# A change to a kernel

A Trainium2 kernel in raw Bass. Each change is traced through the code before it is run; then its result is given, and at the end why.

## The inputs

From the reference program:

~~~python
kernel_name = 'mk_prb_d1_jaxref_r8_1b20d5'
~~~

The reference program's inputs, by name, type and shape:

~~~text
L0_attn_hidden_states: float32 [1, 1024, 512]
L0_attn_q_weight: float32 [512, 512]
L0_attn_q_scale: float32 [512]
L0_attn_k_weight: float32 [128, 512]
L0_attn_k_scale: float32 [128]
L0_attn_v_weight: float32 [128, 512]
L0_attn_v_scale: float32 [128]
L0_attn_o_weight: float32 [512, 512]
L0_attn_o_scale: float32 [512]
L0_ffn_gate_t: int32 [1792, 512]
L0_ffn_up_t: int32 [1792, 512]
L0_ffn_down_t: int32 [512, 1792]
L0_ffn_gate_s: float32 [1792]
L0_ffn_up_s: float32 [1792]
L0_ffn_down_s: float32 [512]
~~~

## The kernel

This version passes the check below. Parts that the changes do not touch are left out, as marked.

~~~python
from contextlib import ExitStack
import concourse.bass as bass
# ... lines 3 to 9 stand in the diff
AX = mybir.AxisListType
RMAX = bass.bass_isa.ReduceOp.max
P = 128
D = 16
EPS = 1e-5
SMALL = 1e-8
# ... lines 16 to 21 stand in the diff
    HC = H // P
    TT = T // P
    HALF = T // 2
    NH, NKV = wq.shape[1] // D, wk.shape[1] // D
    KV = NKV * D
    REP = NH // NKV
# ... lines 28 to 36 stand in the diff
    SCALE = float(D) ** -0.5
    NG = NKV
    NP = NG // 2
    STEPS = 2 * TT
    FU = 2 * FT
# ... lines 42 to 50 stand in the diff
    assert T_AT % 2 == 0
    assert order.index(("T", 0)) > order.index(("A", UNITS - 1)) and len(PROJ) == 6
    assert sum(kind == "F" for kind, _ in order) == FU and sum(kind == "A" for kind, _ in order) == 2 * UNITS
    VY = PROJ.index(V_) % 2
    NORM = [(t, 0, T) for t in range(QT - 1)] + [(QT - 1, 0, HALF), (QT - 1, HALF, HALF)]
    NU = len(NORM)
    O_INVERT, O_NORM, O_SPLIT = [15, 19, 23, 27], [17, 21, 25, 29], [18, 22, 26, 30]
    FILL = 4
    FILLS = [(i, f, part) for i in range(FILL) for f in range(FT) for part in range(2)]
    D_OUT = [20, 24, 28]
# ... lines 61 to 66 stand in the diff
        return gp, s // STEPS, s % STEPS // TT, s % TT
    with ExitStack() as ctx:
        def sb(name, shape, dt):
            return ctx.enter_context(nc.sbuf_tensor(name, shape, dt))
        def sem(name):
            return ctx.enter_context(nc.semaphore(name))
        ps = ctx.enter_context(nc.psum_tensor("ps", [P, 8, 512], F32))
        def bank_pair(r):
            return ps[:, 2 * r:2 * r + 2, :].rearrange("p b n -> p (b n)")
        ident = sb("ident", [P, P], F32)
        ones = sb("ones", [P, P], F32)
# ... lines 78 to 86 left out
        wt = room1[:, 0:HC * NQKV].rearrange("p (c n) -> p c n", c=HC)
        wot = room1[:, HC * NQKV:].rearrange("p (c n) -> p c n", c=HC)
# ... lines 89 to 91 left out
        probs = room2[:, :].rearrange("p (b r n) -> p b r n", b=2, r=REP)
# ... lines 93 to 102 left out
        cqk = sb("cqk", [P, QT + 1], F32)
# ... lines 104 to 116 left out
        xin = hlo[:, :, :].rearrange("p f n -> p (f n)").bitcast(F32)[:, 0:TT * H].rearrange("p (i n) -> p i n", i=TT)
        y = sb("y", [P, 2, T], F32)
# ... lines 119 to 137 stand in the diff
        wo_loaded = sem("wo_loaded")
        vec_loaded = sem("vec_loaded")
        consts_ready = sem("consts_ready")
        kones_ready = sem("kones_ready")
        eps_ready = sem("eps_ready")
        pool_step = sem("pool_step")
# ... lines 144 to 150 left out
        sign_ready = sem("sign_ready")
        mag_ready = sem("mag_ready")
# ... lines 153 to 158 stand in the diff
        y_ready = sem("y_ready")
# ... lines 160 to 167 stand in the diff
        vext_ready = sem("vext_ready")
        vcur_ready = sem("vcur_ready")
        wf_loaded = [sem(f"wf_loaded{i}") for i in range(2)]
        wd_loaded = sem("wd_loaded")
        gate_ready = sem("gate_ready")
# ... lines 173 to 175 left out
        h_ready = sem("h_ready")
        hhi_ready = sem("hhi_ready")
        hlo_ready = sem("hlo_ready")
        q_loaded = [[sem(f"q_loaded{a}{b}") for b in range(2)] for a in range(2)]
        kA_loaded = [sem(f"kA_loaded{a}") for a in range(2)]
        kB_loaded = [sem(f"kB_loaded{a}") for a in range(2)]
        shift_loaded = [[sem(f"shift_loaded{a}{b}") for b in range(2)] for a in range(2)]
# ... lines 183 to 189 stand in the diff
        scores_free = sem("scores_free")
        probs_free = sem("probs_free")
        pv_free = sem("pv_free")
# ... lines 193 to 212 left out
        def normalize_io(eng, u):
# ... lines 214 to 221 left out
            eng.dma_start(y[:, t % 2, c0:c0 + n], heads[:, 0, :, c0:c0 + n]).then_inc(num_loaded[u], 16)
            eng.wait_ge(rsum_ready, u + 1)
            rec = r_scratch[t * HPT:(t + 1) * HPT, c0:c0 + n]
            eng.dma_start(rec.rearrange("h (b n) -> h b n", b=D), rsum[:, u, 0:n // D]).then_inc(rsum_stored[u], 16)
            eng.wait_ge(rsum_stored[u], 16)
# ... lines 227 to 257 stand in the diff
                sp.sem_inc(osb_free[b], 16)
            for i in range(TT):
                sp.dma_start(xin[:, i, :], x_v[i]).then_inc(x_loaded[i], 16)
# ... lines 261 to 263 left out
            sp.dma_start(wot[:, :, :], wo.rearrange("(c p) o -> p c o", p=P)).then_inc(wo_loaded, 16)
            splits = 0
            for what in PROJ:
# ... lines 267 to 284 stand in the diff
                            for hf in range(2):
                                load_queries(g, g, hf)
            sp.wait_ge(q_stored, 48 * QT)
            load_shift(0, 0, 0)
            def half_ended(gp, s, last):
                _, par, hf, _ = at(gp, s - 1)
                v = gp * 4 + s // TT - 1
                g = gp * 2 + par
                if not last:
                    sp.wait_ge(scores_ready, (v + 1) * REP * TT)
# ... lines 295 to 319 left out
        def _(pool):
# ... lines 321 to 327 left out
            nc.gpsimd.memset(ident[:, :], 0.0).then_inc(pool_step, 1)
            pool.wait_ge(pool_step, 1)
            nc.gpsimd.affine_select(out=ident[:, :], in_=ident[:, :], compare_op=ALU.not_equal, fill=1.0, base=0,
                                    pattern=[[-1, P]], channel_multiplier=1).then_inc(consts_ready, 1)
# ... lines 332 to 337 stand in the diff
            def hidden_low(w):
                f, hf = w // 2, w % 2
                pool.wait_ge(hhi_ready, w + 1)
                nc.gpsimd.tensor_tensor(hlo[:, f, hf * HALF:(hf + 1) * HALF], hb[:, w % 2, :],
                                        hhi[:, f, hf * HALF:(hf + 1) * HALF], ALU.subtract).then_inc(hlo_ready, 1)
            for kind, w in order:
# ... lines 344 to 353 left out
                    pool.dma_start(wd[:, :, :], down.rearrange("(f p) h -> p f h", p=P)).then_inc(wd_loaded, 16)
                if w >= 1:
                    hidden_low(w - 1)
            hidden_low(FU - 1)
            pool.wait_ge(vext_ready, 1)
            for g in range(2):
                nc.gpsimd.tensor_copy(vcur[:, g, :, :], vext[:, :, g, :]).then_inc(vcur_ready, 1)
            with pool.Fori(1, NP) as gp:
                for par in range(2):
                    g = gp * 2 + par
                    pool.wait_ge(probs_free, 2 + STEPS * (g - 1))
                    nc.gpsimd.tensor_copy(vcur[:, par, :, :],
                                          vext[:, :, bass.ds(g, 1), :].rearrange("p k g d -> p k (g d)")).then_inc(vcur_ready, 1)
            for u in range(QT - 1):
                normalize_io(pool, u)
            for i in range(TT):
# ... lines 370 to 377 left out
        def _(act):
# ... lines 379 to 407 left out
            for kind, n in order:
# ... lines 409 to 419 left out
                elif kind == "V":
                    act.wait_ge(vscale_ready, 1)
                    act.wait_ge(consts_ready, 3)
                    nc.scalar.activation(vext[:, :, :, 0:D].rearrange("p k g d -> p (k g) d"),
                                         y[:, VY, :].rearrange("p (m d) -> p m d", d=D), ACT.Copy,
                                         scale=vg[:, 3:4]).then_inc(vext_ready, 1)
# ... lines 426 to 439 stand in the diff
                        hidden_high(n - 1)
                    act.wait_ge(gate_ready, n + 1)
                    if n == 0:
                        act.wait_ge(factors_ready, 1)
                    if n >= 2:
                        act.wait_ge(gt_ready, n - 1)
                    nc.scalar.activation(th[:, n % 2, :], ps[:, 4 + 2 * (n % 2), :], ACT.Tanh,
# ... lines 447 to 465 stand in the diff
                nc.scalar.copy(oparts[:, t, 0, c0:c0 + n], y[:, t % 2, c0:c0 + n]).then_inc(o_hi, 1)
            act.wait_ge(up_ready, FU)
# ... lines 468 to 481 left out
                o_high(u)
# ... lines 483 to 489 stand in the diff
                ln += 1
# ... lines 491 to 531 left out
            steps = 0
            def step(ins):
                nonlocal steps
# ... lines 535 to 543 stand in the diff
            nc.vector.tensor_reduce(gain[:, 0:1], usc[:, :], AX.X, ALU.max, apply_absolute_value=True).then_inc(gain_ready, 1)
            step(nc.vector.tensor_scalar(gsc[:, :], gsc[:, :], 0.5, None, ALU.mult))
            dve.wait_ge(gmax_ready, 1)
            step(nc.vector.tensor_scalar(gain[:, 2:3], gain[:, 1:2], 8.0, 1e-30, ALU.mult, ALU.max))
            step(nc.vector.reciprocal(gain[:, 3:4], gain[:, 2:3]))
# ... lines 549 to 557 stand in the diff
                mask, repl, less = gb[:, 0:n_], ga[:, 0:n_], gr[:, 0:n_]
                nc.vector.tensor_scalar(repl, v_, 0.0, HUGE, ALU.is_gt, ALU.mult).then_inc(guard_step, 1)
                nc.vector.tensor_scalar(less, v_, 0.0, HUGE, ALU.is_lt, ALU.mult).then_inc(guard_step, 1)
                nc.vector.tensor_scalar(mask, v_, 0.0, 0.0, ALU.mult, ALU.not_equal).then_inc(guard_step, 1)
# ... lines 562 to 566 left out
            def row_max(n, hf, idx):
# ... lines 568 to 593 stand in the diff
                                            ALU.mult).then_inc(y_ready, 1)
                elif kind == "S" and n == 0:
                    dve.wait_ge(sums_ready, 1)
                    step(nc.vector.tensor_scalar(cqk[:, :], ps[:, 7, 0:QT + 1], 1.0 / H, SMALL, ALU.mult, ALU.max))
# ... lines 598 to 606 stand in the diff
                    if n == 0:
                        dve.wait_ge(factors_ready, 3)
# ... lines 609 to 615 left out
                                                apply_absolute_value=True).then_inc(vmax_ready, 1)
# ... lines 617 to 626 stand in the diff
                    nc.vector.scalar_tensor_tensor(out=gt[:, n % 2, :], in0=th[:, n % 2, :], scalar=1.0,
                                                   in1=ps[:, 4 + 2 * (n % 2), :], op0=ALU.add,
                                                   op1=ALU.mult).then_inc(gt_ready, 1)
# ... lines 630 to 636 left out
                elif kind == "V":
                    dve.wait_ge(vred_ready, 1)
                    step(nc.vector.tensor_scalar(vg[:, 2:3], vg[:, 1:2], TINY, 1.0 / VTOP, ALU.max, ALU.mult))
                    nc.vector.reciprocal(vg[:, 3:4], vg[:, 2:3]).then_inc(vscale_ready, 1)
                    nc.vector.tensor_scalar(sob[:, :], sob[:, :], vg[:, 2:3], None, ALU.mult).then_inc(vscale_ready, 1)
# ... lines 642 to 658 stand in the diff
                nc.vector.reciprocal(rsum[:, u, 0:n], rsum[:, u, 0:n]).then_inc(rsum_ready, 1)
            def normalize_output(u):
                t, c0, n = NORM[u]
# ... lines 662 to 706 left out
        def _(pe):
# ... lines 708 to 715 left out
            def sum_magnitudes(part):
                pe.wait_ge(mag_ready, part + 1)
                if part == 0:
                    pe.wait_ge(consts_ready, 2)
                    for col in range(QT + 1):
                        nc.tensor.matmul(ps[:, 7, col:col + 1], mags[:, col * P:(col + 1) * P], ones[:, 0:1],
# ... lines 722 to 729 stand in the diff
                pe.wait_ge(xlo_ready, TT)
                if n >= 2:
                    pe.wait_ge(y_ready, n - 1)
# ... lines 733 to 739 left out
                else:
                    c0 = NH * D if what == K_ else what * P
                    for hf in range(2):
                        for c in range(HC):
                            for xs in (xhi, xlo):
                                mm = nc.tensor.matmul(ps[:, 2 * (n % 2) + hf, :], sgn[:, c, c0:c0 + P],
                                                      xs[:, c, hf * HALF:(hf + 1) * HALF],
                                                      start=(c == 0 and xs is xhi), stop=(c == HC - 1 and xs is xlo))
                mm.then_inc(proj_ready, 1)
            def feed_forward(w):
                f, hf = w // 2, w % 2
# ... lines 751 to 761 stand in the diff
                            mm = nc.tensor.matmul(ps[:, 4 + 2 * (w % 2) + z, :], wf[:, f % 2, z, c * P:(c + 1) * P],
# ... lines 763 to 856 stand in the diff
            for s in range(2 * STEPS - 1):
# ... lines 858 to 879 left out
def kernel(L0_attn_hidden_states, L0_attn_q_weight, L0_attn_q_scale, L0_attn_k_weight, L0_attn_k_scale,
# ... lines 881 to 885 left out
    _, T, H = L0_attn_hidden_states.shape
    FT = L0_ffn_gate_t.shape[0] // P
# ... lines 888 to 905 left out
    NH = arrays["wq"].shape[1] // D
    NKV = arrays["wk"].shape[1] // D
# ... lines 908 to 915 stand in the diff
    r = run_bass_kernel_spmd(nc, [arrays], core_ids=[0])
    return r.results[0]["out"].reshape(1, T, H)
~~~

## The check

Each version is built for the chip and then run in the instruction-level simulator with its race detector on. The run must end, and the outputs must be finite and agree with the reference within bounds. A version can fail by a data race, a semaphore race, a deadlock, NaN or inf, wrong values, a read of memory that it has not written, or a refusal by the build. The simulator fills memory that was never written with NaN and refuses most reads of bytes that still belong to an earlier tile.

## Change 1, to the kernel above

~~~diff
--- before.py
+++ after.py
@@ -3,7 +3,7 @@
 from concourse import mybir
 F32 = mybir.dt.float32
 F16 = mybir.dt.float16
-BF16 = mybir.dt.bfloat16
+I32 = mybir.dt.int32
 U8 = mybir.dt.uint8
 ALU = mybir.AluOpType
 ACT = mybir.ActivationFunctionType
@@ -16,6 +16,10 @@
 HUGE = 1e6
 VTOP = 16384.0
 TINY = 1e-30
+EXPONENT = 0x7F800000
+POW_MIN, POW_MAX = 2.0 ** -126, 2.0 ** 126
+Q_GAIN = 16.0
+LIFT = 16384.0
 def layer_kernel(nc, x, wq, wk, wv, wo, sq, sk, sv, so, gate, up, down, sg, su, sd, out,
                  q_scratch, k_scratch, o_scratch, r_scratch):
     T, H = x.shape
@@ -28,9 +32,10 @@
     FT = gate.shape[0]
     QT = NH * D // P
     HPT = P // D
-    TERMS = 6
+    TERMS = 3
     KROWS = TERMS * D
-    SROWS = KROWS + 3
+    SROWS = KROWS + 2
+    HI = P // 2
     LN = TT // 2
     UNITS = REP * HALF // P
     NQKV = (NH + 2 * NKV) * D
@@ -42,9 +47,9 @@
     assert KV == P and HC * P == H and QT * P == NH * D and TT % 4 == 0
     K_, V_ = "k", "v"
     PROJ = [K_, 0, V_] + list(range(1, QT))
-    order = ("F0 P0 S0 S1 E0 P1 P2 E1 G0 X0 Y0 F1 G1 F2 E2 X1 P3 F3 Y1 G2 F4 E3 V2 G3 P4 E4 P5 F5 X3 F6 Y3 "
-             "F7 G4 E5 F8 X4 F9 A0 Y4 F10 G5 F11 F12 A1 A2 F13 A3 X5 F14 A4 A5 F15 A6 A7 F16 A8 A9 F17 A10 "
-             "A11 F18 A12 A13 F19 A14 A15 F20 A16 A17 Y5 F21 A18 A19 F22 T0 A20 A21 F23 A22 A23 F24 A24 "
+    order = ("F0 P0 S0 Z0 E0 P1 Z1 G0 Z2 X0 P2 E1 Z3 F1 G1 X1 F2 E2 P3 F3 G2 F4 E3 V2 G3 P4 E4 X3 P5 F5 F6 "
+             "F7 G4 E5 X4 F8 F9 S1 A0 F10 G5 X5 F11 F12 A1 A2 F13 A3 F14 A4 A5 F15 A6 A7 F16 A8 A9 F17 A10 "
+             "A11 F18 A12 A13 F19 A14 A15 F20 A16 A17 F21 A18 A19 F22 T0 A20 A21 F23 A22 A23 F24 A24 "
              "A25 F25 A26 A27 F26 A28 A29 F27 A30 A31 ")
     order = [(step[0], int(step[1:])) for step in order.split()]
     T_AT = [n for kind, n in order[:order.index(("T", 0))] if kind == "F"][-1]
@@ -61,6 +66,20 @@
     tail = "O0 C0 O1 C1 O2 C2 O3 D4 D5 O4 O5 D6 O6 D7 O7"
     tail = [(step[0], int(step[1:])) for step in tail.split()]
     T_STEP = 1
+    BLOCK = TT * REP
+    ROUND = [0, 2, 1, 3]
+    def key_tile(r, j):
+        return (j + (TT // 2) * (r >= REP // 2)) % TT
+    def entry(j, i):
+        e = j * REP + i
+        e += j > T_STEP
+        return e
+    def score_bank(e):
+        return 4 + e % 3
+    T_ENTRY = (T_STEP + 1) * REP
+    assert (BLOCK + 1) % 3 == 0
+    def exps_before(e):
+        return e - 2 if e - 3 < T_ENTRY else max(e - 3, T_ENTRY)
     def at(gp, s):
         gp = gp + s // (2 * STEPS)
         s = s % (2 * STEPS)
@@ -119,19 +138,30 @@
         ga = sb("ga", [P, T], F32)
         gr = sb("gr", [P, T], F32)
         gb = sb("gb", [P, T], U8)
-        parts = sb("parts", [P, 3, T], BF16)
-        res = parts[:, :, :].rearrange("p a n -> p (a n)").bitcast(F32).rearrange("p (b n) -> p b n", b=3)
-        qst = sb("qst", [P, 2, 2, REP, HALF], BF16)
-        mags = qst[:, :, :, :, :].rearrange("p a b h n -> p (a b h n)").bitcast(F32)[:, 0:NQKV + H]
-        kA = sb("kA", [P, 2, T], BF16)
-        kB = sb("kB", [P, 2, T], BF16)
+        parts = sb("parts", [P, 2, 2, T], F16)
+        res = parts[:, :, :, :].rearrange("p b a n -> p (b a n)").bitcast(F32).rearrange("p (b n) -> p b n", b=4)
+        qst = sb("qst", [P, 2, 2, REP, HALF], F16)
+        mags = qst[:, :, :, :, :].rearrange("p a b h n -> p (a b h n)").bitcast(F32)[:, 0:NQKV]
+        kA = sb("kA", [P, 2, HALF], F16)
+        kB = sb("kB", [P, 2, HALF], F16)
+        pick = sb("pick", [P, QT, P], F32)
+        own = sb("own", [P, HPT], F32)
+        power = sb("power", [P, QT + 1], F32)
+        k_down = sb("k_down", [P, 1], F32)
+        both = sb("both", [P, QT], F32)
+        head_max = sb("head_max", [QT, HPT], F32)
+        head_diag = sb("head_diag", [QT, QT, HPT], F32)
+        gam = sb("gam", [P, NH], F32)
+        own_gam = sb("own_gam", [P, QT, HPT], F32)
+        q_div = sb("q_div", [P, QT], F32)
+        q_up = sb("q_up", [P, QT], F32)
         vext = sb("vext", [P, TT, NKV, 2 * D], F32)
         vcur = sb("vcur", [P, 2, TT, 2 * D], F32)
         scrap = vcur[:, :, :, :].rearrange("p g k d -> p (g k d)")
         osb = sb("osb", [P, 2, HALF], F32)
+        omags = osb[:, 0, :]
         nmx = sb("nmx", [P, 2, UNITS], F32)
-        shr = sb("shr", [UNITS, P], F32)
-        shp = sb("shp", [UNITS, 2, 3, P], BF16)
+        shp = sb("shp", [UNITS, 2, 2, P], F16)
         rsum = sb("rsum", [P, QT + 1, T // D], F32)
         x_loaded = [sem(f"x_loaded{i}") for i in range(TT)]
         qkv_loaded = sem("qkv_loaded")
@@ -153,6 +183,14 @@
         sums_ready = sem("sums_ready")
         factor_step = sem("factor_step")
         factors_ready = sem("factors_ready")
+        pick_ready = sem("pick_ready")
+        power_ready = sem("power_ready")
+        both_ready = sem("both_ready")
+        product_ready = sem("product_ready")
+        productT_ready = sem("productT_ready")
+        diag_ready = sem("diag_ready")
+        spread_ready = sem("spread_ready")
+        out_factors_ready = sem("out_factors_ready")
         gain_ready = sem("gain_ready")
         gmax_ready = sem("gmax_ready")
         proj_ready = sem("proj_ready")
@@ -160,8 +198,6 @@
         guard_step = sem("guard_step")
         guarded = sem("guarded")
         hi_ready = sem("hi_ready")
-        rest_ready = sem("rest_ready")
-        mid_ready = sem("mid_ready")
         split_done = sem("split_done")
         k_stored = sem("k_stored")
         q_stored = sem("q_stored")
@@ -183,7 +219,6 @@
         rows_ready = sem("rows_ready")
         rows_free = sem("rows_free")
         maxT_ready = sem("maxT_ready")
-        maxT_free = sem("maxT_free")
         shift_step = sem("shift_step")
         shift_ready = sem("shift_ready")
         scores_ready = sem("scores_ready")
@@ -227,31 +262,34 @@
             if t >= 1:
                 eng.wait_ge(normed, t)
             eng.dma_start(ga[:, c0:c0 + n], rec.unsqueeze(1).to_broadcast([HPT, D, n])).then_inc(rec_loaded[u], 16)
+        def rescale(n):
+            return k_down[:, 0:1] if PROJ[n] == K_ else q_up[:, PROJ[n]:PROJ[n] + 1]
         x_v = x.rearrange("(i p) h -> i p h", p=P)
         block = ctx.enter_context(nc.Block())
         @block.sync
         def _(sp):
             def load_queries(g, par, hf):
                 src = q_scratch[bass.ds(g * REP, REP), :, :, hf * HALF:(hf + 1) * HALF]
-                row = 0
-                for n in (3, 2, 1):
-                    sp.dma_start(qst[row:row + n * D, par, hf],
-                                 src[:, 3 - n:3].rearrange("h t d n -> (t d) h n")).then_inc(q_loaded[par][hf], 16)
-                    row += n * D
+                for low in (0, HI):
+                    sp.dma_start(qst[low:low + KROWS, par, hf],
+                                 src.rearrange("h t d n -> (t d) h n")).then_inc(q_loaded[par][hf], 16)
             def load_keys(buf, loaded, g, par):
-                sp.dma_start(buf[0:KROWS, par, :],
-                             k_scratch[bass.ds(g, 1)].rearrange("g t d n -> (g t d) n")).then_inc(loaded[par], 16)
+                src = k_scratch[bass.ds(g, 1)].rearrange("g t d n -> (g t d) n")
+                for b in range(2):
+                    sp.dma_start(buf[b * HI:b * HI + KROWS, par, :],
+                                 src[:, b * HALF:(b + 1) * HALF]).then_inc(loaded[par], 16)
             def load_shift(v, par, hf):
                 sp.wait_ge(shift_ready, v + 1)
-                for part in range(3):
-                    dst = qst[KROWS + part:KROWS + part + 1, par, hf].rearrange("p h n -> p (h n)")
-                    sp.dma_start(dst, shp[:, hf, part, :]).then_inc(shift_loaded[par][hf], 16)
+                for low in (0, HI):
+                    for part in range(2):
+                        row = low + KROWS + part
+                        dst = qst[row:row + 1, par, hf].rearrange("p h n -> p (h n)")
+                        sp.dma_start(dst, shp[:, hf, part, :]).then_inc(shift_loaded[par][hf], 16)
             def load_weights(w_, c0):
                 sp.dma_start(wt[:, :, c0:c0 + w_.shape[1]],
                              w_.rearrange("(c p) o -> p c o", p=P)).then_inc(qkv_loaded, 16)
             sp.sem_inc(rows_free, 2)
-            sp.sem_inc(maxT_free, 1)
-            sp.sem_inc(scores_free, 2)
+            sp.sem_inc(scores_free, 3)
             sp.sem_inc(probs_free, 2)
             sp.sem_inc(pv_free, 2)
             for b in range(2):
@@ -267,18 +305,19 @@
                 if what == V_:
                     continue
                 splits += 1
-                sp.wait_ge(mid_ready, splits)
                 sp.wait_ge(split_done, splits)
                 if what == K_:
-                    for term, part in enumerate([0, 1, 2, 0, 1, 0]):
-                        sp.dma_start(k_scratch[:, term], parts[:, part, :]).then_inc(k_stored, 16)
+                    for term, part in enumerate([0, 0, 1]):
+                        sp.dma_start(k_scratch[:, term], parts[:, (splits - 1) % 2, part, :]).then_inc(k_stored, 16)
                     sp.wait_ge(k_stored, 16 * TERMS)
+                    sp.wait_ge(kones_ready, 2)
                     for par in range(2):
                         load_keys(kA, kA_loaded, par, par)
                         load_keys(kB, kB_loaded, par, par)
                 else:
-                    for part in range(3):
-                        sp.dma_start(q_scratch[what * HPT:(what + 1) * HPT, 2 - part], parts[:, part, :]).then_inc(q_stored, 16)
+                    for term, part in enumerate([0, 1, 0]):
+                        sp.dma_start(q_scratch[what * HPT:(what + 1) * HPT, term],
+                                     parts[:, (splits - 1) % 2, part, :]).then_inc(q_stored, 16)
                     if what == 0:
                         sp.wait_ge(q_stored, 48)
                         for g in range(2):
@@ -332,6 +371,17 @@
             nc.gpsimd.memset(ones[:, :], 1.0).then_inc(consts_ready, 1)
             load_ffn(0)
             load_ffn(1)
+            nc.gpsimd.memset(pick[:, :, :], 0.0).then_inc(pool_step, 1)
+            nc.gpsimd.memset(own[:, :], 1.0).then_inc(pool_step, 1)
+            pool.wait_ge(pool_step, 3)
+            nc.gpsimd.affine_select(out=pick[:, :, :], in_=pick[:, :, :], compare_op=ALU.not_equal, fill=1.0, base=0,
+                                    pattern=[[-D, 2 * QT], [0, REP], [-1, D]],
+                                    channel_multiplier=1).then_inc(pick_ready, 1)
+            nc.gpsimd.affine_select(out=own[:, :], in_=own[:, :], compare_op=ALU.is_ge, fill=0.0, base=0,
+                                    pattern=[[-D, HPT]], channel_multiplier=1).then_inc(pool_step, 1)
+            pool.wait_ge(pool_step, 4)
+            nc.gpsimd.affine_select(out=own[:, :], in_=own[:, :], compare_op=ALU.is_ge, fill=0.0, base=D - 1,
+                                    pattern=[[D, HPT]], channel_multiplier=-1).then_inc(pick_ready, 1)
             nc.gpsimd.memset(vext[:, :, :, :], 1.0).then_inc(consts_ready, 1)
             pool.wait_ge(gain_ready, 1)
             nc.gpsimd.partition_all_reduce(gain[:, 1:2], gain[:, 0:1], P, RMAX).then_inc(gmax_ready, 1)
@@ -426,14 +476,13 @@
                 elif kind == "X":
                     splits += 1
                     act.wait_ge(guarded, n + 1)
-                    if splits == 2:
+                    act.wait_ge(out_factors_ready, 1 if PROJ[n] == K_ else 2)
+                    if splits == 3:
                         act.wait_ge(k_stored, 16 * TERMS)
-                    elif splits > 2:
-                        act.wait_ge(q_stored, 48 * (splits - 2))
-                    nc.scalar.copy(parts[:, 0, :], y[:, n % 2, :]).then_inc(hi_ready, 1)
-                elif kind == "Y":
-                    act.wait_ge(rest_ready, splits)
-                    nc.scalar.copy(parts[:, 1, :], gr[:, :]).then_inc(mid_ready, 1)
+                    elif splits > 3:
+                        act.wait_ge(q_stored, 48 * (splits - 3))
+                    nc.scalar.activation(parts[:, (splits - 1) % 2, 0, :], y[:, n % 2, :], ACT.Copy,
+                                         scale=rescale(n)).then_inc(hi_ready, 1)
                 elif kind == "F":
                     f = n // 2
                     if n >= 1:
@@ -447,19 +496,19 @@
                                          scale=gsc[:, f:f + 1]).then_inc(th_ready, 1)
             hidden_high(FU - 1)
             def exps(gp, s):
-                _, _, _, kt = at(gp, s)
+                gp_, par, hf, j = at(gp, s)
                 step = gp * (2 * STEPS) + s
                 act.wait_ge(probs_free, step + 1)
-                for r in range(REP):
-                    act.wait_ge(scores_ready, step * REP + r + 1)
-                    nc.scalar.activation(probs[:, s % 2, r, :], ps[:, 4 + r % 2, :], ACT.Exp,
-                                         scale=SCALE).then_inc(scores_free, 1)
+                for i, r in enumerate(ROUND):
+                    act.wait_ge(scores_ready, step * REP + i + 1)
+                    nc.scalar.activation(probs[:, s % 2, r, :], ps[:, score_bank(entry(j, i)), :], ACT.Exp,
+                                         scale=gam[:, bass.ds(gp_ * (2 * REP) + par * REP + r, 1)]).then_inc(scores_free, 1)
             def take_output(gp, s):
                 _, par, hf, _ = at(gp, s - 1)
                 v = gp * 4 + s // TT - 1
                 act.wait_ge(probs_free, (v + 1) * TT + 2)
                 act.wait_ge(osb_free[hf], 16 * (gp * 2 + par + 1))
-                nc.scalar.copy(osb[:, hf, :], ps[:, 6 + hf, :]).then_inc(pv_free, 1)
+                nc.scalar.copy(osb[:, hf, :], ps[:, 7, :]).then_inc(pv_free, 1)
             def o_high(u):
                 t, c0, n = NORM[u]
                 act.wait_ge(normed, u + 1)
@@ -483,7 +532,8 @@
         @block.vector
         def _(dve):
             nc.vector.memset(eps[:, :], EPS).then_inc(eps_ready, 1)
-            nc.vector.memset(kB[KROWS:P, :, :], 1.0).then_inc(kones_ready, 1)
+            for low in (P // 4, 3 * P // 4):
+                nc.vector.memset(kB[low:low + P // 4, :, :], LIFT).then_inc(kones_ready, 1)
             ln = 0
             def ln_result(ins):
                 nonlocal ln
@@ -535,9 +585,8 @@
                 steps += 1
                 ins.then_inc(factor_step, 1)
                 dve.wait_ge(factor_step, steps)
-            def magnitudes(w_, c0):
-                n = w_.shape[2]
-                nc.vector.tensor_reduce(mags[:, c0:c0 + n], w_.rearrange("p c n -> p n c"), AX.X, ALU.add,
+            def magnitudes(sums, w_):
+                nc.vector.tensor_reduce(sums, w_.rearrange("p c n -> p n c"), AX.X, ALU.add,
                                         apply_absolute_value=True).then_inc(mag_ready, 1)
             dve.wait_ge(vec_loaded, 16 * 7)
             step(nc.vector.tensor_tensor(usc[:, :], usc[:, :], gsc[:, :], ALU.mult))
@@ -549,9 +598,7 @@
             step(nc.vector.tensor_scalar(usc[:, :], usc[:, :], gain[:, 3:4], 0.5, ALU.mult, ALU.mult))
             nc.vector.tensor_scalar(dsb[:, :], dsb[:, :], gain[:, 2:3], None, ALU.mult).then_inc(factors_ready, 1)
             dve.wait_ge(qkv_loaded, 48)
-            magnitudes(wt, 0)
-            dve.wait_ge(wo_loaded, 16)
-            magnitudes(wot, NQKV)
+            magnitudes(mags, wt)
             guards = 0
             def guard(v_, n_):
                 nonlocal guards
@@ -568,26 +615,19 @@
                 dve.wait_ge(rows_ready, n + 1)
                 nc.vector.tensor_reduce(nmx[:, hf, idx:idx + 1], bank_pair(idx % 2), AX.X, ALU.max,
                                         negate=True).then_inc(rows_free, 1)
-            def split_max(v, hf, stage):
-                maxT = ps[0:UNITS, 6 + hf, 0:P]
-                if stage == 0:
-                    dve.wait_ge(maxT_ready, v + 1)
-                    nc.vector.tensor_copy(shp[:, hf, 0, :], maxT).then_inc(shift_step, 1)
-                elif stage == 1:
-                    dve.wait_ge(shift_step, 2 * v + 1)
-                    nc.vector.tensor_tensor(shr[:, :], maxT, shp[:, hf, 0, :], ALU.subtract).then_inc(maxT_free, 1)
-                elif stage == 2:
-                    dve.wait_ge(maxT_free, v + 2)
-                    nc.vector.tensor_copy(shp[:, hf, 1, :], shr[:, :]).then_inc(shift_step, 1)
-                else:
-                    dve.wait_ge(shift_step, 2 * v + 2)
-                    nc.vector.tensor_tensor(shp[:, hf, 2, :], shr[:, :], shp[:, hf, 1, :], ALU.subtract).then_inc(shift_ready, 1)
+            def split_max(v, hf, first=False):
+                maxT = ps[0:UNITS, 6 if first else score_bank(T_ENTRY), 0:P]
+                dve.wait_ge(maxT_ready, v + 1)
+                nc.vector.tensor_scalar(shp[:, hf, 0, :], maxT, 1.0 / LIFT, None, ALU.mult).then_inc(shift_step, 1)
+                dve.wait_ge(shift_step, v + 1)
+                nc.vector.scalar_tensor_tensor(out=shp[:, hf, 1, :], in0=maxT, scalar=1.0 / LIFT, in1=shp[:, hf, 0, :],
+                                               op0=ALU.mult, op1=ALU.subtract).then_inc(shift_ready, 1)
             splits = 0
             for kind, n in order:
                 if kind == "E" and PROJ[n] == V_:
                     dve.wait_ge(proj_ready, n + 1)
                     dve.wait_ge(factors_ready, 3)
-                    dve.wait_ge(mid_ready, splits)
+                    dve.wait_ge(hi_ready, splits)
                     nc.vector.tensor_tensor(y[:, n % 2, :].rearrange("p (k m) -> p k m", m=KV),
                                             bank_pair(n % 2).rearrange("p (k m) -> p k m", m=KV),
                                             svb[:, :].unsqueeze(1).to_broadcast([P, TT, KV]),
@@ -598,9 +638,42 @@
                     nc.vector.tensor_tensor(cqk[:, :], cqk[:, :], scqk[:, :], ALU.mult).then_inc(factors_ready, 1)
                     step(nc.vector.tensor_scalar(ga[:, 0:KV], ps[:, 7, KV:2 * KV], 1.0 / H, SMALL, ALU.mult, ALU.max))
                     nc.vector.tensor_tensor(svb[:, :], ga[:, 0:KV], svb[:, :], ALU.mult).then_inc(factors_ready, 1)
+                elif kind == "Z" and n == 0:
+                    step(nc.vector.tensor_scalar(power[:, :].bitcast(I32), cqk[:, :].bitcast(I32), EXPONENT, None,
+                                                 ALU.bitwise_and))
+                    nc.vector.tensor_scalar(power[:, :], power[:, :], POW_MIN, POW_MAX, ALU.max, ALU.min).then_inc(power_ready, 1)
+                    dve.wait_ge(power_ready, 1)
+                    nc.vector.reciprocal(k_down[:, :], power[:, QT:QT + 1]).then_inc(out_factors_ready, 1)
+                elif kind == "Z" and n == 1:
+                    dve.wait_ge(both_ready, 1)
+                    step(nc.vector.tensor_tensor(both[:, :], power[:, 0:QT], ps[:, 7, 2 * KV:2 * KV + QT], ALU.mult))
+                    nc.vector.tensor_scalar(both[:, :], both[:, :], POW_MIN, POW_MAX, ALU.max,
+                                            ALU.min).then_inc(product_ready, 1)
+                elif kind == "Z" and n == 2:
+                    dve.wait_ge(productT_ready, 1)
+                    step(nc.vector.tensor_reduce(head_max[:, :],
+                                                 ps[0:QT, 7, 3 * KV:4 * KV].rearrange("t (h d) -> t h d", d=D), AX.X, ALU.max))
+                    nc.vector.tensor_tensor(head_diag[:, :, :], head_max[:, :].unsqueeze(1).to_broadcast([QT, QT, HPT]),
+                                            ident[0:QT, 0:QT].unsqueeze(2).to_broadcast([QT, QT, HPT]),
+                                            ALU.mult).then_inc(diag_ready, 1)
+                elif kind == "Z":
+                    dve.wait_ge(spread_ready, 1)
+                    dve.wait_ge(pick_ready, 2)
+                    spread = ps[:, 7, 2 * KV + QT:2 * KV + QT + NH]
+                    nc.vector.tensor_scalar(gam[:, :], spread, SCALE / Q_GAIN, None, ALU.mult).then_inc(factor_step, 1)
+                    steps += 1
+                    step(nc.vector.tensor_tensor(own_gam[:, :, :], spread.rearrange("p (t h) -> p t h", h=HPT),
+                                                 own[:, :].unsqueeze(1).to_broadcast([P, QT, HPT]), ALU.mult))
+                    step(nc.vector.tensor_reduce(q_div[:, :], own_gam[:, :, :], AX.X, ALU.add))
+                    step(nc.vector.reciprocal(q_div[:, :], q_div[:, :]))
+                    nc.vector.scalar_tensor_tensor(out=q_up[:, :], in0=ps[:, 7, 2 * KV:2 * KV + QT], scalar=Q_GAIN,
+                                                   in1=q_div[:, :], op0=ALU.mult,
+                                                   op1=ALU.mult).then_inc(out_factors_ready, 1)
                 elif kind == "S":
+                    dve.wait_ge(wo_loaded, 16)
+                    magnitudes(omags, wot)
                     dve.wait_ge(sums_ready, 2)
-                    step(nc.vector.tensor_scalar(scrap, ps[:, 6, :], 1.0 / H, SMALL, ALU.mult, ALU.max))
+                    step(nc.vector.tensor_scalar(scrap, ps[:, 0, :], 1.0 / H, SMALL, ALU.mult, ALU.max))
                     nc.vector.tensor_tensor(sob[:, :], scrap, sob[:, :], ALU.mult).then_inc(factors_ready, 1)
                 elif kind == "G":
                     dve.wait_ge(y_ready, n + 1)
@@ -617,10 +690,9 @@
                 elif kind == "X":
                     splits += 1
                     dve.wait_ge(hi_ready, splits)
-                    nc.vector.tensor_tensor(gr[:, :], y[:, n % 2, :], parts[:, 0, :], ALU.subtract).then_inc(rest_ready, 1)
-                elif kind == "Y":
-                    dve.wait_ge(mid_ready, splits)
-                    nc.vector.tensor_tensor(parts[:, 2, :], gr[:, :], parts[:, 1, :], ALU.subtract).then_inc(split_done, 1)
+                    nc.vector.scalar_tensor_tensor(out=parts[:, (splits - 1) % 2, 1, :], in0=y[:, n % 2, :], scalar=rescale(n),
+                                                   in1=parts[:, (splits - 1) % 2, 0, :], op0=ALU.mult,
+                                                   op1=ALU.subtract).then_inc(split_done, 1)
                 elif kind == "F":
                     f, hf = n // 2, n % 2
                     dve.wait_ge(th_ready, n + 1)
@@ -642,17 +714,17 @@
                 elif kind == "A":
                     row_max(n, n // UNITS, n % UNITS)
                 elif kind == "T":
-                    for stage in range(4):
-                        split_max(0, 0, stage)
+                    split_max(0, 0, True)
             def step_rows(gp, s, last):
-                gp_, par, hf, kt = at(gp, s)
-                if not (last and (par == 1 or s == 2 * STEPS)):
-                    ga_ = gp_ * 2 + par + 1
-                    for j in range(2):
-                        idx = 2 * kt + j
-                        row_max(ga_ * (2 * UNITS) + hf * UNITS + idx, hf, idx)
-                if T_STEP < kt <= T_STEP + 4 and not (last and s >= STEPS + TT):
-                    split_max(gp * 4 + s // TT + 1, 1 - hf, kt - T_STEP - 1)
+                gp_, par, hf, j = at(gp, s)
+                with_rows = not (last and (par == 1 or s == 2 * STEPS))
+                ga_ = gp_ * 2 + par + 1
+                if with_rows:
+                    row_max(ga_ * (2 * UNITS) + hf * UNITS + 2 * j, hf, 2 * j)
+                if j == T_STEP + 1 and not (last and s >= STEPS + TT):
+                    split_max(gp * 4 + s // TT + 1, 1 - hf)
+                if with_rows:
+                    row_max(ga_ * (2 * UNITS) + hf * UNITS + 2 * j + 1, hf, 2 * j + 1)
             def invert(u):
                 dve.wait_ge(sums_loaded[u], 16)
                 n = NORM[u][2] // D
@@ -722,8 +794,25 @@
                                          start=True, stop=True)
                     mm = nc.tensor.matmul(ps[:, 7, KV:2 * KV], ones[:, :], mags[:, NH * D + KV:NQKV], start=True, stop=True)
                 else:
-                    mm = nc.tensor.matmul(ps[:, 6, :], ones[:, :], mags[:, NQKV:], start=True, stop=True)
+                    pe.wait_ge(y_ready, len(PROJ))
+                    mm = nc.tensor.matmul(ps[:, 0, :], ones[:, :], omags, start=True, stop=True)
                 mm.then_inc(sums_ready, 1)
+            def head_factors(stage):
+                if stage == 0:
+                    pe.wait_ge(pick_ready, 1)
+                    pe.wait_ge(power_ready, 1)
+                    for t in range(QT):
+                        mm = nc.tensor.matmul(ps[:, 7, 2 * KV + t:2 * KV + t + 1], pick[:, t, :], power[:, QT:QT + 1],
+                                              start=True, stop=True)
+                    mm.then_inc(both_ready, 1)
+                elif stage == 1:
+                    pe.wait_ge(product_ready, 1)
+                    nc.tensor.transpose(ps[0:QT, 7, 3 * KV:4 * KV], both[:, :], ident[:, :]).then_inc(productT_ready, 1)
+                elif stage == 2:
+                    pe.wait_ge(diag_ready, 1)
+                    nc.tensor.matmul(ps[:, 7, 2 * KV + QT:2 * KV + QT + NH], ones[0:QT, :],
+                                     head_diag[:, :, :].rearrange("q t h -> q (t h)"), start=True,
+                                     stop=True).then_inc(spread_ready, 1)
             def project(n):
                 what = PROJ[n]
                 pe.wait_ge(sign_ready, 1 if n == 0 else 2)
@@ -751,11 +840,12 @@
                 pe.wait_ge(wf_loaded[f % 2], 32 * (f // 2 + 1))
                 pe.wait_ge(xlo_ready, LN if w == 0 else TT)
                 if w == 1:
-                    pe.wait_ge(factors_ready, 4)
+                    pe.wait_ge(factors_ready, 3)
+                    pe.wait_ge(out_factors_ready, 2)
                 elif w >= 2:
                     pe.wait_ge(h_ready, w - 1)
                 if w == T_AT + 1:
-                    pe.wait_ge(maxT_free, 2)
+                    pe.wait_ge(shift_ready, 1)
                 for z, ready in ((0, gate_ready), (1, up_ready)):
                     for c in range(HC):
                         for xs in (xhi, xlo):
@@ -763,94 +853,111 @@
                                                   xs[:, c, hf * HALF:(hf + 1) * HALF],
                                                   start=(c == 0 and xs is xhi), stop=(c == HC - 1 and xs is xlo))
                     mm.then_inc(ready, 1)
+            def half_rows(par, hf, idx, b):
+                head, qt = idx // (HALF // P), idx % (HALF // P)
+                low = b * HI
+                return nc.tensor.matmul(ps[:, 2 * (idx % 2) + b, :],
+                                        qst[low:low + KROWS, par, hf, head, qt * P:(qt + 1) * P],
+                                        kA[low:low + KROWS, par, :], start=True, stop=True)
             def rows(n, par, hf, idx):
-                head, qt = idx // (HALF // P), idx % (HALF // P)
                 pe.wait_ge(rows_free, n + 1)
-                for b in range(2):
-                    mm = nc.tensor.matmul(ps[:, 2 * (idx % 2) + b, :], qst[0:KROWS, par, hf, head, qt * P:(qt + 1) * P],
-                                          kA[0:KROWS, par, b * HALF:(b + 1) * HALF], start=True, stop=True)
-                mm.then_inc(rows_ready, 1)
-            def transpose_max(v, hf):
+                half_rows(par, hf, idx, 0)
+                half_rows(par, hf, idx, 1).then_inc(rows_ready, 1)
+            def transpose_max(v, hf, bank):
                 pe.wait_ge(rows_free, 2 + (v + 1) * UNITS)
-                pe.wait_ge(maxT_free, v + 1)
-                nc.tensor.transpose(ps[0:UNITS, 6 + hf, 0:P], nmx[:, hf, :], ident[:, :]).then_inc(maxT_ready, 1)
+                nc.tensor.transpose(ps[0:UNITS, bank, 0:P], nmx[:, hf, :], ident[:, :]).then_inc(maxT_ready, 1)
             for kind, n in order:
                 if kind == "P":
                     project(n)
                 elif kind == "S":
                     sum_magnitudes(n)
+                elif kind == "Z":
+                    head_factors(n)
                 elif kind == "F":
                     feed_forward(n)
                 elif kind == "A":
                     if n == 0:
-                        pe.wait_ge(y_ready, len(PROJ))
-                        pe.wait_ge(kA_loaded[0], 16)
+                        pe.wait_ge(factors_ready, 4)
+                        pe.wait_ge(kA_loaded[0], 32)
                     if n % UNITS == 0:
-                        pe.wait_ge(q_loaded[0][n // UNITS], 48)
+                        pe.wait_ge(q_loaded[0][n // UNITS], 32)
                     rows(n, 0, n // UNITS, n % UNITS)
                 elif kind == "T":
                     pe.wait_ge(h_ready, T_AT)
-                    transpose_max(0, 0)
+                    transpose_max(0, 0, 6)
             def down_proj(i, f, part):
                 if f == 0 and part == 0:
                     if i < 4:
                         pe.wait_ge(wd_loaded, 16)
                         pe.wait_ge(rows_free, 2 + NG * 2 * UNITS)
-                    elif i < 6:
-                        pe.wait_ge(scores_free, 2 + NG * STEPS * REP)
+                    elif i < 7:
+                        pe.wait_ge(scores_free, 3 + NG * STEPS * REP)
                     else:
-                        pe.wait_ge(pv_free, 2 * NG + i - 5)
+                        pe.wait_ge(pv_free, 2 + 2 * NG)
                 mm = nc.tensor.matmul(ps[:, i, :], (hhi, hlo)[part][:, f, i * P:(i + 1) * P], wd[:, f, :],
                                       start=(f == 0 and part == 0), stop=(f == FT - 1 and part == 1))
                 if f == FT - 1 and part == 1:
                     mm.then_inc(down_ready, 1)
-            def scores(gp, s, last):
-                gp_, par, hf, kt = at(gp, s)
-                step_ = gp * (2 * STEPS) + s
-                if kt == 0:
-                    pe.wait_ge(q_loaded[par][hf], 48 * (gp_ + 1))
-                    pe.wait_ge(shift_loaded[par][hf], 48 * (gp_ + 1))
+            def scores(gp, s, last, opening=False):
+                gp_, par, hf, j = at(gp, s)
+                block_ = gp * 4 + s // TT
+                if j == 0:
+                    pe.wait_ge(q_loaded[par][hf], 32 * (gp_ + 1))
+                    pe.wait_ge(shift_loaded[par][hf], 64 * (gp_ + 1))
                     if hf == 0:
-                        pe.wait_ge(kB_loaded[par], 16 * (gp_ + 1))
+                        pe.wait_ge(kB_loaded[par], 32 * (gp_ + 1))
                 with_rows = not (last and par == 1)
-                if with_rows and kt == 0:
-                    pe.wait_ge(q_loaded[1 - par][hf], 48 * (gp_ + par + 1))
+                if with_rows and j == 0:
+                    pe.wait_ge(q_loaded[1 - par][hf], 32 * (gp_ + par + 1))
                     if hf == 0:
-                        pe.wait_ge(kA_loaded[1 - par], 16 * (gp_ + par + 1))
+                        pe.wait_ge(kA_loaded[1 - par], 32 * (gp_ + par + 1))
                 if not with_rows:
                     fill = list(range(len(FILLS) * (s - STEPS) // STEPS, len(FILLS) * (s - STEPS + 1) // STEPS))
-                for r in range(REP):
-                    pe.wait_ge(scores_free, step_ * REP + r + 1)
-                    nc.tensor.matmul(ps[:, 4 + r % 2, :], kB[0:SROWS, par, kt * P:(kt + 1) * P],
-                                     qst[0:SROWS, par, hf, r, :], start=True, stop=True).then_inc(scores_ready, 1)
-                    if r == 0 and with_rows:
-                        for idx in (2 * kt, 2 * kt + 1):
-                            rows((gp_ * 2 + par + 1) * (2 * UNITS) + hf * UNITS + idx, 1 - par, hf, idx)
-                    elif r == 0:
+                transposes = not (last and s >= STEPS + TT)
+                for i, r in enumerate(ROUND):
+                    kt = key_tile(r, j)
+                    half = kt // (TT // 2)
+                    low = half * HI
+                    e = entry(j, i)
+                    pe.wait_ge(scores_free, block_ * BLOCK + exps_before(e) + 3)
+                    if e - 3 == T_ENTRY and transposes:
+                        pe.wait_ge(shift_ready, block_ + 2)
+                    if opening and i == 2:
+                        pe.wait_ge(h_ready, FU)
+                    nc.tensor.matmul(ps[:, score_bank(e), :],
+                                     kB[low:low + SROWS, par, kt % (TT // 2) * P:(kt % (TT // 2) + 1) * P],
+                                     qst[low:low + SROWS, par, hf, r, :], start=True, stop=True).then_inc(scores_ready, 1)
+                    if with_rows:
+                        idx = 2 * j + i // 2
+                        n = (gp_ * 2 + par + 1) * (2 * UNITS) + hf * UNITS + idx
+                        if i % 2 == 0:
+                            pe.wait_ge(rows_free, n + 1)
+                        mm = half_rows(1 - par, hf, idx, 1 - half)
+                        if i % 2 == 1:
+                            mm.then_inc(rows_ready, 1)
+                    elif i == 0:
                         for n in fill:
                             down_proj(*FILLS[n])
-                    elif r == 2 and s > 0:
+                    if i == 2 and not opening:
                         times_values(gp, s - 1)
-                if kt == T_STEP and not (last and s >= STEPS + TT):
+                if j == T_STEP and transposes:
+                    pe.wait_ge(scores_free, block_ * BLOCK + exps_before(T_ENTRY) + 3)
+                    transpose_max(block_ + 1, 1 - hf, score_bank(T_ENTRY))
+            def times_values(gp, s):
+                gp_, par, hf, j = at(gp, s)
+                step_ = gp * (2 * STEPS) + s
+                if j == 0:
                     pe.wait_ge(pv_free, gp * 4 + s // TT + 2)
-                    transpose_max(gp * 4 + s // TT + 1, 1 - hf)
-            def times_values(gp, s):
-                gp_, par, hf, kt = at(gp, s)
-                step_ = gp * (2 * STEPS) + s
-                if kt == 0:
-                    pe.wait_ge(pv_free, gp * 4 + s // TT + 1)
-                    pe.wait_ge(maxT_free, gp * 4 + s // TT + 2)
                     if hf == 0:
                         pe.wait_ge(vcur_ready, gp * 2 + par + 1)
-                pe.wait_ge(scores_free, 2 + (step_ + 1) * REP)
+                pe.wait_ge(scores_free, 3 + (step_ + 1) * REP)
                 for r in range(REP):
-                    mm = nc.tensor.matmul(ps[32 * r:32 * r + 32, 6 + hf, :], vcur[:, par, kt, :], probs[:, s % 2, r, :],
-                                          start=(kt == 0), stop=(kt == TT - 1))
+                    mm = nc.tensor.matmul(ps[32 * r:32 * r + 32, 7, :], vcur[:, par, key_tile(r, j), :], probs[:, s % 2, r, :],
+                                          start=(j == 0), stop=(j == TT - 1))
                 mm.then_inc(probs_free, 1)
             pe.wait_ge(h_ready, FU - 1)
-            pe.wait_ge(kones_ready, 1)
-            scores(0, 0, False)
-            pe.wait_ge(h_ready, FU)
+            pe.wait_ge(kones_ready, 2)
+            scores(0, 0, False, opening=True)
             with pe.Fori(0, NP - 1) as gp:
                 for s in range(2 * STEPS):
                     scores(gp, s + 1, False)
@@ -908,8 +1015,8 @@
     nc = bacc.Bacc("TRN2", target_bir_lowering=False, num_devices=1)
     args = [nc.dram_tensor(n, arrays[n].shape, mybir.dt.from_np(arrays[n].dtype), kind="ExternalInput").ap() for n in _INS]
     args.append(nc.dram_tensor("out", (T, H), F32, kind="ExternalOutput").ap())
-    args.append(nc.dram_tensor("q_scratch", (NH, 3, D, T), BF16, kind="Internal").ap())
-    args.append(nc.dram_tensor("k_scratch", (NKV, 6, D, T), BF16, kind="Internal").ap())
+    args.append(nc.dram_tensor("q_scratch", (NH, 3, D, T), F16, kind="Internal").ap())
+    args.append(nc.dram_tensor("k_scratch", (NKV, 3, D, T), F16, kind="Internal").ap())
     args.append(nc.dram_tensor("o_scratch", (NH * 2 * D, T), F32, kind="Internal").ap())
     args.append(nc.dram_tensor("r_scratch", (NH, T), F32, kind="Internal").ap())
     layer_kernel(nc, *args)
~~~

### Trace

1. The diff, in order.
- Constants: BF16 goes; I32, EXPONENT, POW limits, Q_GAIN and LIFT come.
- TERMS is 3, KROWS 48, SROWS 50, HI 64. `order` loses Y and gains Z0-Z3; S1 moves after F9. `entry`, `score_bank` and `exps_before` are new.
- Buffers: `parts` becomes fp16 in two slots, `kA`/`kB` are halved, `pick`...`q_up` are new, `omags` aliases `osb`, `shr` is dropped.
- Semaphores: eight added; `rest_ready`, `mid_ready`, `maxT_free` removed.
- SP: queries and keys loaded at partitions 0 and 64; shift loads doubled.
- Pool: `pick` and `own` masks. ACT: scaled fp16 split, exps scaled by `gam`, output taken from bank 7.
- DVE: Z stages, a two-part shift. PE: `head_factors`, scores in banks 4-6, values in bank 7, rows interleaved.
- DRAM scratch becomes fp16.

2. Sizes. KV == P gives NKV 8. Six projections give QT 4, NH 32, REP 4. The 512-wide banks fit T 1024, H 512, TT 8, HALF 512. UNITS is 16, STEPS 16, FU 28. `mags` needs 768 floats of the 4096 in `qst`; `res` is 4 x 512 floats from 8192 bytes of `parts`. `kA`, `kB` and the shift buffers shrink about as much as `parts` and `pick` grow.

3. Z chain and bank 7. S0 leaves columns 0-4 and 128-255. DVE reads both before `power_ready`, the second read being waited for by `step`. PE Z0 then writes columns 256-259, Z1 writes 384-511 after `product_ready`, Z2 writes 260-291 after `diag_ready`. Each follows the preceding DVE read. Does `start=True` destroy columns 256-259, read again in Z3? The Trainium skill's PSUM page says it clears bits, not data, so they survive. F1 uses banks 6 and 7, and waits `out_factors_ready` 2, posted by the last bank 7 reader.

4. Z order for deadlock. PE: F0 P0 S0 Z0 P1 Z1 Z2 P2 F1. DVE: F0 S0 Z0 Z1 G0 Z2 X0 Z3 F1. Z1 on PE needs DVE Z1, which needs PE's Z0. Z2 needs G0, which needs E0. X0 needs ACT X0, which needs `guarded` 1 and `out_factors_ready` 1 from Z0. No cycle.

5. Arithmetic. `pick` is 1 where p = 16a + d, for column (a, rep, d): 8 x 4 x 16 = 512 columns, so the key power is spread to each query channel. `head_diag` summed by `ones[0:QT, :]` gives head_max[t, h] on every partition. q is multiplied by 16 * kpow / headmax, k divided by kpow, `gam` is headmax * SCALE / 16: the product is restored. Query terms [0,1,0] against key terms [0,0,1] give hi·hi, lo·hi, hi·lo. The LIFT rows return the shift; an error in it is common to a query row and cancels in softmax.

6. Operands. DVE instructions in Z1, Z3 and `split_max` have one PSUM tensor input each. The mask 0x7F800000 is applied on an int32 view, where bits pass raw. fp16 writes go to SBUF, not PSUM. The row and score matmuls' operands start together at 0 or 64, with K 48 or 50. `gam` at a `bass.ds` offset is a scale operand, and `pick` has a three-level pattern over a contiguous view; neither contradicts a printed rule, though the builder's check is not visible.

7. Splits. X0 uses slot 0, X1 slot 1, X3 slot 0, X4 slot 1, X5 slot 0. ACT waits `k_stored` 48 at split 3, `q_stored` 48 at split 4, 96 at split 5: the stores of splits 1, 2 and 3. SP needs only `split_done`, since DVE posts it after `hi_ready`. E2 overwrites y slot 0 after `hi_ready` 2; E3 and E5 follow DVE's X1 and X3, which waited for ACT. The E4 guard against V's reader is in left-out lines.

8. S1. Bank 0 is free: PE waits `y_ready` 6. `omags` is written by DVE and read by PE; ACT overwrites `osb` only after later PE increments of `probs_free`. `scrap` aliases `vcur`; Pool writes `vcur` after `hidden_low(FU - 1)`, far downstream of S1. `sob` is now scaled at V2 before S1; the products commute, and a waited `step` lies between. A0 waits `factors_ready` 4 before reusing bank 0.

9. Loads. `kones_ready` 2 precedes `load_keys`; memsets cover partitions 32-63 and 96-127, loads 0-47 and 64-111, so 48-49 and 112-113 remain LIFT. Counts: queries 2 DMAs, 32; keys 2, 32; shift 4, 64. All waits match.

10. Score banks. Entries 0-7, transpose at 8, then 9-32; 33 entries return to bank 4. e=0 in block 1 waits 33, so 30 exps: entry 30 is the 30th. e=3 waits 4: one exp. e=11 shares bank 6 with the transpose and waits `shift_ready` block+2. e=12 waits 9 exps: entry 9 is the ninth. e=32 waits 29: entry 29. The transpose waits six exps, covering entry 5. ACT's ROUND order matches the entries.

11. Could e=11 stall DVE? It sits at j=2, i=2. DVE runs row 4, fed by i=0 and 1, then `split_max`, fed by the transpose at the end of j=1, then row 5. The shift arrives without i=2. In rowless blocks `split_max` stands alone. It closes.

12. Row tiles. The PSUM page warns that two row tiles may not write one bank together. Scores alternate partitions 0 and 64 into banks 4-6; `half_rows` takes `1 - half` into banks 0-3. Neighbours differ in bank, and reuse waits `scores_free` or `rows_free`. `rows_ready` on the second half covers the first, as matmuls complete in order.

13. Opening. `h_ready` 27 frees banks 4 and 5; entry 2 waits 28 for bank 6. T0 takes bank 6 after `h_ready` 22, covering F21; F23 waits `shift_ready` 1.

14. Bank 7. Block b's first values wait `pv_free` b+2, thus b outputs taken. `take_output(8)` needs `probs_free` 10, posted by times_values(7) inside scores(8). It must run on ACT before exps(9) can block, because i=3 of step 9 follows times_values(8). Those calls are left out. Down projections wait 3+512 exps and `pv_free` 18, both reached.

15. Old key reloads. The last `half_rows` now follows the final score of a block, so a `kA` reload keyed only to `scores_ready` for those same rows would be early. The reload lines are left out; `qst[par, hf]` itself is safe, since current rows read `1 - par`.

16. No printed line yields a fault. The riskiest new access is the bank 6 transpose between scores, closed by `if e - 3 == T_ENTRY and transposes:` with its wait. Remaining doubt rests on unseen ACT and SP loops and builder checks. The forecast is a pass.

Verdict before the run: it passes the check (chance of passing: 73 in 100).

### Result

The version failed with a semaphore race.

~~~text
SemaphoreRace: Activation (I-686) waits for semaphore $144 q_stored >= 96, which can be met by SP (I-98) (incremented it to 64), SP (I-99) (incremented it to 80), SP (I-100) (incremented it to 96) and also by SP (I-102) (incremented it to 112), SP (I-103) (incremented it to 128), SP (I-104) (incremented it to 144): on hardware the wait may pass after either.
~~~

## Trying a fix

Activation (I-686) is the wait `act.wait_ge(q_stored, 48 * (splits - 3))` at split 5: 96, the stores of query tiles 0 and 1. SP (I-98) to (I-100) are tile 1's three stores, SP (I-102) to (I-104) tile 2's. SP issues tile 2's after `split_done` 4, which split 5 does not follow, so six DMAs share one semaphore and tile 2's increments can fill the count while tile 1 still reads slot 0. The two-slot `splits - 3` set this off; with `splits - 2`, every later store followed the wait. Tile 2's increments must come after this wait or after the 96 it counts. An SP wait for 96 before tile 2's stores supplies that and keeps both slots. Waiting on ACT for 144 would lose them. The waits for 48 are already covered by SP's own.

~~~diff
--- before.py
+++ after.py
@@ -316,4 +316,6 @@
                         load_keys(kB, kB_loaded, par, par)
                 else:
+                    if what >= 2:
+                        sp.wait_ge(q_stored, 48 * what)
                     for term, part in enumerate([0, 1, 0]):
                         sp.dma_start(q_scratch[what * HPT:(what + 1) * HPT, term],
~~~

SP now issues tile 2's stores only after `q_stored` 96 and tile 3's after 144, so each later increment follows the ones a wait counted. No deadlock comes with it: SP waits only on DMAs that it has already issued. The remaining risk is a fault that this one hid, most likely in the left-out reload lines: the last `half_rows` of a block now follows the block's final `scores_ready`. That leaves a pass likely but not certain. Chance of passing: 77 in 100.

The patched version passed the check.

The run confirms that the race is gone; the patched version was not run on a chip. The patch cures the fault and keeps both slots, giving up overlap between successive tiles' stores. The wait for 144 is surplus: tile 3's stores already follow split 5. "which split 5 does not follow" is false: split 5 waits `guarded` 6, after DVE's X4, but not for SP. The reload forecast guessed at left-out lines.

## Why change 1 failed

By the checker's rule, on a semaphore that only equal DMA increments raise, an increment that a `wait_ge` did not count is safe only if ordered after the wait or after the increments it counted. Before the change, each ACT wait covered all query stores yet issued, and the next needed the split behind it. A chip could be harmed: by the Trainium skill's DMA page, completion is not FIFO per issuing engine, so ACT could overwrite slot 0 under split 3's store, corrupting `q_scratch`.

The trace in hindsight. Step 7 is wrong: "ACT waits `k_stored` 48 at split 3, `q_stored` 48 at split 4, 96 at split 5: the stores of splits 1, 2 and 3." It matched totals and assumed that the 96 could come only from splits 2 and 3, without asking which stores SP could have issued by then. In the failing version only `if what == 0:` waited on `q_stored` inside SP's loop, which kept the split 4 wait sound and left the split 5 wait open.

Step 16, "No printed line yields a fault", falls with it. Step 15's doubt over the `kA` reload met no report: the patched version passed without a change there.

To carry over. When a DMA source buffer goes from one slot to two, list for each wait on the shared store semaphore every DMA that may already be issued; if the wait's value is below their total, and the later stores are ordered neither after the wait nor after the increments that it counts, a later store can satisfy it, so make the issuer wait for the earlier stores before it issues the later ones or count each slot on its own semaphore.
